# A change to a kernel

A Trainium2 kernel in raw Bass. Each change is traced through the code before it is run; then its result is given, and at the end why.

## The inputs

The reference program's inputs, by name, type and shape:

~~~text
x: float32 [4, 256, 256]
ctx_512: float32 [4, 256, 64]
mask_SxS2_bk1: bool [256, 256]
mask_BxS2_bf0: bool [4, 256]
g_xattn: float32 [2]
g_ffn: float32 [2]
L0_xattn_Wq: float32 [64, 64]
L0_xattn_Wk: float32 [64, 64]
L0_xattn_gamma_raw: float32 []
L0_ffn_gate_up_proj: float32 [4, 256, 512]
L0_ffn_down_proj: float32 [4, 256, 256]
L1_xattn_Wq: float32 [64, 64]
L1_xattn_bq: float32 [64]
L1_xattn_Wk: float32 [64, 64]
L1_xattn_bk: float32 [64]
L1_ffn_gate_w: float32 [256, 64]
L1_ffn_w_gate: float32 [64, 256, 96]
L1_ffn_w_up: float32 [64, 256, 96]
L1_ffn_w_down: float32 [64, 96, 256]
~~~

## The kernel

This version passes the check below. Parts that the changes do not touch are left out, as marked.

~~~python
from contextlib import ExitStack
import concourse.bass as bass
from concourse import mybir
F32 = mybir.dt.float32
U8 = mybir.dt.uint8
BF16 = mybir.dt.bfloat16
F16 = mybir.dt.float16
I32 = mybir.dt.int32
U32 = mybir.dt.uint32
ALU = mybir.AluOpType
ACT = mybir.ActivationFunctionType
P = 128
# ... lines 13 to 15 left out
TOP_K_EXPERTS = 8
MASKED = -1e35
FLOOR = -1e30
REMOVED = -3e38
N_BANKS = 8
BANK = 512
PHASES = 2
CAP = 96
# ... lines 24 to 36 stand in the diff
    C = ctx_in.shape[2]
    NT = B * S // P
    HB = S // P
    NE0, _, GU = gate_up.shape
    I0 = GU // 2
    KC = D // P
    IC = I0 // P
    T = B * S
# ... lines 45 to 48 left out
    ROUNDS = -(-TOPK // 8)
# ... lines 50 to 55 left out
    REGION = -(-(T // PHASES) // CAP) * CAP
    NP = NE // 2
    PAIRS = PHASES * NP
    UNITS = 2 * PAIRS
    HT = NT // PHASES
# ... lines 61 to 70 left out
    Y_MAIN, Y_OVER = NP * 2 * CAP, (-(-(T * TOP_K_EXPERTS) // CAP // 2) * 2 + 2) * CAP
    y_dram = nc.dram_tensor("expert_y", [2 * Y_MAIN + Y_OVER, D], F32, kind="Internal").ap()
    def y_row(p):
        return Y_OVER + pair_of_experts(p) * 2 * CAP + (0 if p < NP else Y_MAIN)
    with ExitStack() as stack:
        def sb(name, shape, dt=F32):
            return stack.enter_context(nc.sbuf_tensor(name, shape, dt))
        def sem(name):
            return stack.enter_context(nc.semaphore(name))
        ident = sb("ident", [P, P])
        xs = sb("xs", [P, NT, D])
# ... lines 82 to 88 left out
        sim = sb("sim", [P, NT, S])
        work = sb("work", [P, NT, S])
        top8 = sb("top8", [P, NT, ROUNDS, 8])
        adj = sb("adj", [P, NT, S])
        scores = sb("scores", [P, NT, S])
        x3 = scores
        mask_s8 = sb("mask_s8", [P, HB, S], U8)
        mask_b8 = sb("mask_b8", [P, B, S], U8)
        pen_s = sb("pen_s", [P, HB, S])
        pen_b = sb("pen_b", [P, B, S])
        pen = sb("pen", [P, NT, S])
# ... lines 100 to 113 left out
        xn = sb("xn", [P, NT, D])
# ... lines 115 to 128 left out
        logits = sb("logits", [P, NT, NE])
        logits_left = sb("logits_left", [P, NT, NE])
# ... lines 131 to 138 left out
        before = sb("before", [P, P], BF16)
# ... lines 140 to 144 left out
        place8 = sb("place8", [P, NT, TOP_K_EXPERTS])
        place_at = sb("place_at", [P, NT, TOP_K_EXPERTS], U32)
        x_rows = sb("x_rows", [P, NT, D])
        empty_rows = sb("empty_rows", [P, 2 * D])
        pick_w = sb("pick_w", [P, NT, TOP_K_EXPERTS])
        n_over = sb("n_over", [P, NR])
        n_over_i = sb("n_over_i", [P, 2, NR], I32)
# ... lines 152 to 154 left out
        region_id = sb("region_id", [P, NR])
        over_y_row = sb("over_y_row", [P, NR])
        pick_over = sb("pick_over", [P, NT, TOP_K_EXPERTS])
        pick_pair = sb("pick_pair", [P, NT, TOP_K_EXPERTS])
# ... lines 159 to 164 stand in the diff
        over_list = sb("over_list", [1, 3, P], I32)
        over_total = sb("over_total", [1, 4], I32)
        def flat(home):
            return home[:].rearrange("p t s -> p (t s)")
        WG, WD = 2 * KC * 2 * I1, 2 * D
        wgu_own = sb("wgu", [P, 1, 7 * WG])
        wd_own = sb("wd", [P, 1, 3 * WD])
        homes = [flat(t) for t in (base, adj, sim, xn, pen, y0_t, xs)]
        wgu_at = [flat(wgu_own)[:, n * WG:(n + 1) * WG] for n in range(7)]
        for home in homes:
            wgu_at += [home[:, n * WG:(n + 1) * WG] for n in range(2)]
        proj_flat, pen_b_flat, wd_flat, ctx_flat = flat(proj_rows), flat(pen_b), flat(wd_own), flat(ctx_rows)
        in_home = [home[0:I1, 2 * WG:2 * WG + WD] for home in homes]
        wd_at = [proj_flat[0:I1, n * WD:(n + 1) * WD] for n in range(8)] + [wd_flat[0:I1, n * WD:(n + 1) * WD] for n in range(3)]
        wd_at += [ctx_flat[0:I1, 0:WD], in_home[0], in_home[1], in_home[2]]
        wd_at += [in_home[3], in_home[4], pen_b_flat[0:I1, 0:WD], in_home[5], pen_b_flat[0:I1, WD:2 * WD], in_home[6]]
        wgu = [w.rearrange("p (h k n) -> p h k n", h=2, k=KC) for w in wgu_at]
        wd = [w.rearrange("p (h d) -> p h d", h=2) for w in wd_at]
# ... lines 183 to 194 stand in the diff
            return over_home[:, cut[-2]:cut[-1]]
        over_x_row = over_buffer(D)[0:CAP]
        over_x_t = over_buffer(KC * CAP).rearrange("p (k c) -> p k c", k=KC)
        over_wgu = over_buffer(KC * 2 * I1).rearrange("p (k n) -> p k n", k=KC)
        over_wd = over_buffer(D)[0:I1]
        over_silu, over_h = over_buffer(CAP)[0:I1], over_buffer(CAP)[0:I1]
        over_y = over_buffer(D)[0:CAP]
        picked_part = over_buffer(TOP_K_EXPERTS * NE).rearrange("p (k n) -> p k n", k=TOP_K_EXPERTS)
        psum = stack.enter_context(nc.psum_tensor("psum", [P, N_BANKS, BANK], F32))
        ld = {n: sem("ld_" + n) for n in ("x", "ctx", "w", "bias", "gates", "ms", "mb", "gu", "down", "router")}
        ident_zero, ident_ready = sem("ident_zero"), sem("ident_ready")
        bank_filled = sem("bank_filled")
        evac = {who: sem(who + "_evac") for who in ("act", "dve")}
        tanh_ready = sem("tanh_ready")
        coef_ready = sem("coef_ready")
        dve_step = sem("dve_step")
        pen_step, pen_ready = sem("pen_step"), sem("pen_ready")
        sig_ready, adj_ready = sem("sig_ready"), sem("adj_ready")
        base_ready = sem("base_ready")
        var_ready, rstd_ready, shift_ready = sem("var_ready"), sem("rstd_ready"), sem("shift_ready")
        top8_ready, rest_ready = sem("top8_ready"), sem("rest_ready")
        ab_ready = sem("ab_ready")
        xn_ready = sem("xn_ready")
        h0_ready = sem("h0_ready")
        ebias_ready, exp_ready, dead_ready = sem("ebias_ready"), sem("exp_ready"), sem("dead_ready")
        l_neg_ready, e_ready, rw_ready = sem("l_neg_ready"), sem("e_ready"), sem("rw_ready")
        consts_ready, rows_ready, rows_cleared = sem("consts_ready"), sem("rows_ready"), sem("rows_cleared")
        x3_ready, x_rows_ready = sem("x3_ready"), sem("x_rows_ready")
        chosen_ready, place_ready = sem("chosen_ready"), sem("place_ready")
        placed_a = [sem(f"placed_a{g}") for g in range(TOP_K_EXPERTS // 2)]
        placed_b = [sem(f"placed_b{b}") for b in range(B // 2)]
        x_landed = [sem(f"x_landed{n}") for n in range(X_RING)]
        w_landed = [sem(f"w_landed{n}") for n in range(W_RING)]
        y_landed = [sem(f"y_landed{n}") for n in range(Y_RING)]
        xt_filled, xt_copied, gu_filled = sem("xt_filled"), sem("xt_copied"), sem("gu_filled")
        silu1_ready, h_ready, y_filled, y_ready = sem("silu1_ready"), sem("h_ready"), sem("y_filled"), sem("y_ready")
        over_diag_ready, over_list_filled, over_ready = sem("over_diag_ready"), sem("over_list_filled"), sem("over_ready")
        over_x, over_w, over_landed = sem("over_x"), sem("over_w"), sem("over_landed")
        over_xt_filled, over_xt_copied, over_gu_filled = sem("over_xt_filled"), sem("over_xt_copied"), sem("over_gu_filled")
        over_silu_ready, over_h_ready = sem("over_silu_ready"), sem("over_h_ready")
# ... lines 235 to 240 stand in the diff
            fills.append((name, engine))
            return len(fills) - 1
        F_CTX, F_PROJ, F_SIM, F_SCORE = {}, {}, {}, {}
        F_CTX[0] = add_fill("ctx", "act")
        F_W = add_fill("w", "dve")
        F_PROJ[0, 0], F_PROJ[1, 0] = add_fill("q0", "act"), add_fill("k0", "dve")
        F_SIM[0], F_SIM[1] = add_fill("sim", "dve"), add_fill("sim", "act")
        F_CTX[1] = add_fill("ctx", "act")
        F_PROJ[0, 1], F_PROJ[1, 1] = add_fill("q0", "act"), add_fill("k0", "act")
        F_SIM[2], F_SIM[3] = add_fill("sim", "act"), add_fill("sim", "act")
# ... lines 251 to 313 left out
        def need(eng, semaphore, n):
            if not (isinstance(n, int) and n <= 0):
                eng.wait_ge(semaphore, n)
        def load_over(eng):
            eng.wait_ge(over_ready, 1)
            return eng.value_load(over_total[0:1, 0:1], min_val=1, max_val=MAX_OVER)
        def load_over_entry(eng, n, j, most):
            return eng.value_load(over_list[0:1, n, bass.ds(j, 1)], min_val=0, max_val=most)
        OVER_XT, OVER_Y, OVER_GU = 6, 6, 7
        def pick_of(n):
# ... lines 324 to 329 stand in the diff
            sp.dma_start(ctx_rows[:], ctx_f).then_inc(ld["ctx"], 16)
            for i, w in enumerate((wq0, wk0, wq1, wk1)):
                sp.dma_start(w_rows[:, i, :], w).then_inc(ld["w"], 16)
            sp.dma_start(bias1[:, 0:1], bq1.rearrange("(c a) -> c a", a=1)).then_inc(ld["bias"], 16)
            sp.dma_start(bias1[:, 1:2], bk1.rearrange("(c a) -> c a", a=1)).then_inc(ld["bias"], 16)
            sp.dma_start(xs[:], x_f).then_inc(ld["x"], 16)
# ... lines 336 to 339 left out
            sp.dma_start(mask_b8[:].rearrange("p b s -> p (b s)"), mask_bs.rearrange("(a b) s -> a (b s)", a=1).to_broadcast([P, B * S])).then_inc(ld["mb"], 16)
# ... lines 341 to 346 left out
            by_pair = rows_dram[0:NR * REGION].rearrange("(e r) d -> e (r d)", e=PAIRS)
            sp.dma_start(by_pair[:, 0:2 * CAP * D].rearrange("e (p n) -> p e n", p=CAP),
                         empty_rows[0:CAP].rearrange("p (a n) -> p a n", a=1).to_broadcast([CAP, PAIRS, 2 * D])).then_inc(rows_cleared, 16)
            def clear_y(first, last):
                part = y_dram[first:last].rearrange("(e p h) d -> p e (h d)", p=CAP, h=2)
                sp.dma_start(part, empty_rows[0:CAP].rearrange("p (a n) -> p a n", a=1).to_broadcast(list(part.shape))).then_inc(y_cleared, 16)
            def load_weights(p):
# ... lines 354 to 360 stand in the diff
            def load_first_rows(p):
                n = p % X_RING
                if p < TOP_K_EXPERTS // 2:
                    sp.wait_ge(placed_a[p], 16 * 2 * HT)
# ... lines 365 to 368 left out
            def load_over_weights(pair, half):
                sp.dma_start(over_wgu.rearrange("p k n -> p (k n)"),
                             w_gate_up[bass.ds(pair, 1), :, bass.ds(half, 1)].rearrange("a p h n -> p (a h n)")).then_inc(over_w, 16)
                sp.dma_start(over_wd, w_down[bass.ds(pair, 1), :, bass.ds(half, 1)].rearrange("a p h d -> p (a h d)")).then_inc(over_w, 16)
            def load_over_rows(first):
                sp.dma_start(over_x_row, rows_dram[bass.ds(first, 2 * CAP)].rearrange("(p h) d -> p h d", h=2)[:, 0]).then_inc(over_x, 16)
            def run_over():
                total_over = load_over(sp)
                with sp.Fori(0, total_over) as j:
                    first_next = load_over_entry(sp, 0, j + 1, NR * REGION)
                    pair_next = load_over_entry(sp, 1, j + 1, NP - 1)
                    half_next = load_over_entry(sp, 2, j + 1, 1)
                    sp.wait_ge(over_xt_filled, j + 1)
                    load_over_rows(first_next)
                    sp.wait_ge(over_y_filled, j + 1)
                    load_over_weights(pair_next, half_next)
                    sp.wait_ge(over_y_ready, j + 2)
                    sp.dma_start(y_dram[bass.ds(j * CAP, CAP)], over_y).then_inc(over_landed, 16)
                return total_over
            emptied(sp, F_SCORE[B - 1])
            for p in range(7):
                load_weights(p)
            clear_y(0, Y_OVER)
            clear_y(y_row(PAIRS - 3), y_row(PAIRS - 1) + 2 * CAP)
            sp.wait_ge(var_ready, layernorm_count(1, B - 1))
            for p in range(7, 13):
                load_weights(p)
            sp.wait_ge(bank_filled, F_XNT[B - 1] + 1)
            for p in range(13, 15):
                load_weights(p)
            sp.wait_ge(bank_filled, F_UP[2 * NE0 - 1] + 1)
            for p in range(X_FIRST):
                load_first_rows(p)
            sp.wait_ge(bank_filled, F_YT[B - 1] + 1)
            sp.wait_ge(ebias_ready, NT)
            for p in range(15, 19):
                load_weights(p)
            sp.wait_ge(x3_ready, NT)
# ... lines 407 to 422 stand in the diff
                sp.dma_start(out_f[:, t], x3[:, t]).then_inc(stored, 16)
            sp.wait_ge(stored, 16 * NT)
            sp.wait_ge(over_x, total_over * 16 + 16)
            sp.wait_ge(over_w, total_over * 32 + 32)
            sp.sem_inc(over_begun, 1)
        @block.gpsimd
        def _(pool):
            pool.memset(ident[:], 0.0).then_inc(ident_zero, 1)
            pool.wait_ge(ident_zero, 1)
            pool.affine_select(out=ident[:], in_=ident[:], compare_op=ALU.not_equal, fill=1.0, base=0,
# ... lines 433 to 449 left out
            pool.tensor_scalar(pen_s[:], mask_s8[:], MASKED, None, ALU.mult).then_inc(pen_step, 1)
# ... lines 451 to 453 left out
            for b in range(B):
                for h in range(HB):
                    pool.tensor_tensor(pen[:, b * HB + h], pen_s[:, h], pen_b[:, b], ALU.add).then_inc(pen_ready, 1)
            def inverse_deviation(n, b):
                tiles, count = span(b), layernorm_count(n, b)
                pool.wait_ge(var_ready, count)
                pool.tensor_tensor(rstd[:, n, tiles], var_eps[:, n, tiles], minus_half[:, tiles], ALU.pow).then_inc(rstd_ready, 1)
                pool.wait_ge(rstd_ready, count)
                pool.tensor_tensor(shift[:, n, tiles], neg_mean[:, n, tiles], rstd[:, n, tiles], ALU.mult).then_inc(shift_ready, 1)
# ... lines 463 to 473 left out
            pool.tensor_scalar(a_scale[:], rstd[:, 0], coef[:, 2:3], 1.0, ALU.mult, ALU.add).then_inc(ab_ready, 1)
# ... lines 475 to 485 left out
            def scatter(t, k, placed):
                pool.indirect_dma_start(rows_dram, bass.IndirectOffsetOnAxis(ap=place_at[:, t, k:k + 1], axis=0),
                                        x_rows[:, t, :], None).then_inc(placed, 16)
            def place_first_half(placed_from, placed_to):
                for n in range(placed_from, placed_to):
                    g, t, k = n // (2 * HT), n // 2 % HT, 2 * (n // (2 * HT)) + n % 2
                    if n < 2 * HT and n % (2 * HB) == 0:
                        pool.wait_ge(rows_cleared, 16)
                        pool.wait_ge(place_ready, n // (2 * HB) + 1)
                        pool.wait_ge(x_rows_ready, HB * (n // (2 * HB) + 1))
# ... lines 496 to 505 left out
            for b in (2, 3):
                pool.wait_ge(place_ready, b + 1)
                pool.wait_ge(x_rows_ready, HB * (b + 1))
# ... lines 509 to 511 left out
            def gather(n):
                t, k = pick_of(n)
                if n >= G_RING:
                    pool.wait_ge(summed, n - G_RING + 1)
                pool.indirect_dma_start(gathered[:, n % G_RING], None, y_dram[0:Y_MAIN + Y_OVER] if t < HT else y_dram,
                                        bass.IndirectOffsetOnAxis(ap=gather_at[:, t, k:k + 1], axis=0)).then_inc(gather_landed[n % G_RING], 16)
            def y_stored(last):
                for p in range(last - Y_RING + 1, last + 1):
                    pool.wait_ge(y_landed[p % Y_RING], 16 * (p // Y_RING + 1))
            y_stored(NP - 1)
            total_over = load_over(pool)
            pool.wait_ge(over_landed, total_over * 16 + 1)
            pool.sem_inc(over_begun, 1)
            pool.wait_ge(dead_ready, B)
# ... lines 526 to 535 stand in the diff
                if i >= N_BANKS:
                    emptied(pe, i - N_BANKS)
            pe.wait_ge(ident_ready, 1)
            def transpose_ctx(half):
                begin(F_CTX[half])
                for t in range(NT // 2):
                    last = pe.transpose(bank(F_CTX[half])[0:C, t * P:(t + 1) * P], ctx_rows[:, half * (NT // 2) + t, :], ident[:])
# ... lines 543 to 580 left out
            def transpose_adj(b):
                i = F_ADJT[b]
                begin(i)
                pe.wait_ge(adj_ready, HB * (b + 1))
# ... lines 585 to 589 left out
            def transpose_normed(fill, rows, ready, b):
                i = fill[b]
                begin(i)
                pe.wait_ge(ready, HB * (b + 1))
# ... lines 594 to 669 left out
            def rank_rows(b):
                i = F_RANK[b]
                begin(i)
                pe.wait_ge(chosen_ready, b + 1)
                for h in range(HB):
                    t = b * HB + h
                    at = bank(i)[:, h * NE:(h + 1) * NE]
# ... lines 677 to 693 left out
            for t in range(NT):
                phase, n = t // (NT // PHASES), t % (NT // PHASES)
# ... lines 696 to 709 left out
            def gate_up1(u):
# ... lines 711 to 714 left out
                need(pe, h_ready, u - 1)
                for part in range(2):
                    for k in range(KC):
                        last = pe.matmul(psum[0:I1, 2 + h, part * CAP:(part + 1) * CAP], wgu[w_slot(p)][:, h, k, part * I1:(part + 1) * I1],
                                         x_slots_t[:, h, k, :], start=k == 0, stop=k == KC - 1)
                last.then_inc(gu_filled, 1)
            def down1(u):
                p, h = u // 2, u % 2
                pe.wait_ge(h_ready, u + 1)
                need(pe, y_ready, u - 1)
                pe.matmul(psum[0:CAP, 4 + h, 0:D], h1_t[:, h], wd[w_slot(p)][:, h], start=True, stop=True).then_inc(y_filled, 1)
            def list_over():
# ... lines 727 to 732 stand in the diff
                    pe.wait_ge(over_x, j * 16 + 16)
                    pe.wait_ge(over_y_ready, j + 1)
                    pe.sem_inc(over_begun, 1)
                    for k in range(KC):
                        last = pe.transpose(psum[:, OVER_XT, k * CAP:(k + 1) * CAP], over_x_row[:, k * P:(k + 1) * P], ident[0:CAP, 0:CAP])
                    last.then_inc(over_xt_filled, 1)
                    pe.wait_ge(over_xt_copied, j + 1)
                    pe.wait_ge(over_w, j * 32 + 32)
                    pe.sem_inc(over_begun, 1)
                    for part in range(2):
                        for k in range(KC):
                            last = pe.matmul(psum[0:I1, OVER_GU, part * CAP:(part + 1) * CAP], over_wgu[:, k, part * I1:(part + 1) * I1],
                                             over_x_t[:, k, :], start=k == 0, stop=k == KC - 1)
                    last.then_inc(over_gu_filled, 1)
                    pe.wait_ge(over_h_ready, j + 1)
                    pe.sem_inc(over_begun, 1)
                    pe.matmul(psum[0:CAP, OVER_Y, KC * CAP:KC * CAP + D], over_h, over_wd, start=True, stop=True).then_inc(over_y_filled, 1)
            transpose_slots(0)
            transpose_slots(1)
# ... lines 752 to 757 stand in the diff
                if u:
                    down1(u - 1)
                if u + 2 < UNITS:
                    transpose_slots(u + 2)
            down1(UNITS - 1)
        @block.scalar
        def _(act):
# ... lines 765 to 791 left out
            for b in range(B):
                emptied(act, F_SIM[b])
                act.activation(adj[:, span(b)], sim[:, span(b)], ACT.Sigmoid).then_inc(sig_ready, 1)
# ... lines 795 to 801 left out
            for t in range(NT):
                act.activation(base[:, t], xs[:, t], ACT.Identity, bias=a_shift[:, t:t + 1], scale=a_scale[:, t:t + 1]).then_inc(base_ready, 1)
            def normalise(n, b):
                act.wait_ge(shift_ready, layernorm_count(n, b))
                for t in tiles_of(b):
                    dst, ready = (x_rows[:, t], x_rows_ready) if n == 3 else (xn[:, t], xn_ready)
                    act.activation(dst, xs[:, t], ACT.Identity, bias=shift[:, n, t:t + 1], scale=rstd[:, n, t:t + 1]).then_inc(ready, 1)
# ... lines 809 to 832 left out
            def copy_logits(b):
                filled(F_LOGIT[b])
                act.copy(logits[:, span(b)].rearrange("p h n -> p (h n)"), bank(F_LOGIT[b])[:, 0:HB * NE]).then_inc(evac["act"], 1)
            def exp_logits(b):
                act.wait_ge(l_neg_ready, b + 1)
                for t in tiles_of(b):
                    act.activation(e_val[:, t], logits[:, t], ACT.Exp, bias=l_neg[:, t:t + 1]).then_inc(e_ready, 1)
            def finish_x3(b):
                act.wait_ge(dead_ready, b + 1)
                for t in tiles_of(b):
                    act.activation(x3[:, t], xs[:, t], ACT.Identity, bias=dead_nan[:, t:t + 1]).then_inc(x3_ready, 1)
# ... lines 844 to 885 left out
            evacuate_xnt(F_XNT2, False, 3)
            exp_logits(2)
            copy_logits(3)
            exp_logits(3)
# ... lines 890 to 895 stand in the diff
                act.activation(silu1[:, u % 2], psum[0:I1, 2 + u % 2, 0:CAP], ACT.Silu).then_inc(silu1_ready, 1)
            def copy_y(u):
                p, h = u // 2, u % 2
                act.wait_ge(y_filled, u + 1)
                if h == 0 and p >= Y_RING:
                    act.wait_ge(y_landed[p % Y_RING], 16 * (p // Y_RING))
                act.copy(y_slots[p % Y_RING][:, h], psum[0:CAP, 4 + h, 0:D]).then_inc(y_ready, 1)
            def run_over():
                total_over = load_over(act)
                act.sem_inc(over_y_ready, 1)
                with act.Fori(0, total_over) as j:
                    act.wait_ge(over_gu_filled, j + 1)
                    act.activation(over_silu, psum[0:I1, OVER_GU, 0:CAP], ACT.Silu).then_inc(over_silu_ready, 1)
                    act.wait_ge(over_y_filled, j + 1)
                    act.wait_ge(over_landed, j * 16 + 1)
                    act.copy(over_y, psum[0:CAP, OVER_Y, KC * CAP:KC * CAP + D]).then_inc(over_y_ready, 1)
            def store_y(p):
                n = p % Y_RING
                act.wait_ge(y_ready, 2 * p + 2)
                if p == NP:
                    act.wait_ge(y_cleared, 32)
                act.dma_start(y_dram[y_row(p):y_row(p) + 2 * CAP].rearrange("(p h) d -> p (h d)", h=2),
                              y_slots[n].rearrange("p h d -> p (h d)")).then_inc(y_landed[n], 16)
            def load_rows(p):
                n = p % X_RING
                if p == X_FIRST:
                    for placed in placed_a:
                        act.wait_ge(placed, 16 * 2 * HT)
                if p == NP:
                    for placed in placed_b:
                        act.wait_ge(placed, 16 * HB * TOP_K_EXPERTS)
# ... lines 927 to 943 left out
        def _(dve):
            steps = [0]
            def link(ins):
                steps[0] += 1
                ins.then_inc(dve_step, 1)
                dve.wait_ge(dve_step, steps[0])
            def filled(i):
                dve.wait_ge(bank_filled, i + 1)
            def statistics(n, b):
                tiles, both = tiles_of(b), span(b)
# ... lines 954 to 960 left out
                dve.tensor_scalar(var_eps[:, n, both], mv[:, n, both, 1], EPS, None, ALU.add).then_inc(var_ready, 1)
# ... lines 962 to 968 left out
            def keep_top(b):
                emptied(dve, F_SIM[b])
                tiles = range(b * HB, (b + 1) * HB)
                for r in range(ROUNDS):
                    for t in tiles:
                        if r:
                            dve.wait_ge(rest_ready, t % HB + 1 + HB * ((ROUNDS - 1) * b + r - 1))
                        dve.max(top8[:, t, r], (work if r else sim)[:, t]).then_inc(top8_ready, 1)
                    if r < ROUNDS - 1:
                        for t in tiles:
                            dve.wait_ge(top8_ready, t % HB + 1 + HB * (ROUNDS * b + r))
# ... lines 980 to 1008 left out
            def masked_scores(b):
                tiles = tiles_of(b)
                dve.wait_ge(rstd_ready, layernorm_count(2, b))
                for t in tiles:
                    last = dve.scalar_tensor_tensor(out=work[:, t], in0=xs[:, t], scalar=mv[:, 2, t, 0:1], in1=scores[:, t],
# ... lines 1014 to 1022 left out
            def add_softmax(b):
                tiles, both = tiles_of(b), span(b)
# ... lines 1025 to 1031 left out
                for t in tiles:
                    last = dve.scalar_tensor_tensor(out=xs[:, t], in0=work[:, t], scalar=inv_sum[:, t:t + 1], in1=xs[:, t],
# ... lines 1034 to 1036 left out
            def choose_experts(b):
                tiles, both = tiles_of(b), span(b)
# ... lines 1039 to 1047 left out
            def place_rows(b):
                tiles, both = tiles_of(b), span(b)
# ... lines 1050 to 1097 left out
            dve.tensor_scalar(n_over[:], bank(F_COUNT)[:, 0:NR], 1.0, -1.0, ALU.max, ALU.add).then_inc(evac["dve"], 1)
            emptied(dve, F_COUNT)
            def list_over(step):
                region, chunk, later, second, pair = (over_of[:, n:n + 1] for n in range(5))
# ... lines 1102 to 1133 left out
                elif step == 9:
                    dve.tensor_scalar(over_diag[:, 0], ident[:], chunk, None, ALU.mult)
                    dve.tensor_scalar(over_diag[:, 1], ident[:], pair, None, ALU.mult)
                    dve.tensor_scalar(over_diag[:, 2], ident[:], second, None, ALU.mult).then_inc(over_diag_ready, 1)
                elif step == 13:
                    dve.wait_ge(over_list_filled, 1)
                    link(dve.tensor_copy(over_list[:].rearrange("p n j -> p (n j)"), psum[0:1, OVER_GU, 0:3 * P]))
                    dve.sem_inc(over_ready, 1)
# ... lines 1142 to 1146 left out
            def router_weights(b, step):
                tiles, both = tiles_of(b), span(b)
                if step == 0:
                    dve.wait_ge(e_ready, tiles.stop)
                    dve.wait_ge(chosen_ready, b + 1)
                    for t in tiles:
                        last = dve.scalar_tensor_tensor(out=e_val[:, t], in0=chosen[:, t], scalar=1.0, in1=e_val[:, t], op0=ALU.mult,
                                                        op1=ALU.mult, accum_out=e_sum[:, t:t + 1])
                    link(last)
                elif step == 1:
                    link(dve.reciprocal(e_scale[:, both], e_sum[:, both]))
                    link(dve.tensor_scalar(e_scale[:, both], e_scale[:, both], tg[:, 3:4], None, ALU.mult))
                else:
                    dve.tensor_tensor(rw[:, both], e_val[:, both], e_scale[:, both].rearrange("p (t a) -> p t a", a=1).to_broadcast([P, HB, NE]),
                                      ALU.mult).then_inc(rw_ready, 1)
            def find_picks(t, step):
                def of_picks(row):
                    return row.rearrange("p (a n) -> p a n", a=1).to_broadcast([P, TOP_K_EXPERTS, NE])
                if step == 0:
                    at = place8[:, t].rearrange("p (k a) -> p k a", a=1).to_broadcast([P, TOP_K_EXPERTS, NE])
                    link(dve.tensor_tensor(picked, of_picks(place[:, t]), at, ALU.is_equal))
                elif step == 1:
                    link(dve.tensor_tensor(picked_part, picked, of_picks(rw[:, t]), ALU.mult))
                elif step == 2:
                    link(dve.tensor_reduce(pick_w[:, t], picked_part, mybir.AxisListType.X, ALU.add))
                elif step == 3:
# ... lines 1173 to 1179 stand in the diff
                elif step == 1:
# ... lines 1181 to 1186 stand in the diff
                    link(dve.tensor_scalar(pick_int[:], pick_int[:], 1, None, ALU.arith_shift_right))
                    link(dve.tensor_tensor(pick_over[:], pick_over[:], pick_int[:], ALU.add))
                elif step == 4:
                    link(dve.scalar_tensor_tensor(out=pick_pair[:], in0=pick_pair[:], scalar=-2.0 * (REGION - CAP), in1=place8[:], op0=ALU.mult, op1=ALU.add))
                    dve.tensor_scalar(pick_pair[:, 0:HT], pick_pair[:, 0:HT], -1.0 - Y_MAIN + Y_OVER, None, ALU.add)
                    link(dve.tensor_scalar(pick_pair[:, HT:NT], pick_pair[:, HT:NT], -1.0 + Y_MAIN + Y_OVER, None, ALU.add))
                elif step == 5:
                    link(dve.tensor_tensor(pick_over[:], pick_over[:], pick_pair[:], ALU.subtract))
                elif step == 6:
                    link(dve.scalar_tensor_tensor(out=pick_over[:], in0=pick_slot[:], scalar=2.0 * CAP, in1=pick_over[:], op0=ALU.is_gt, op1=ALU.mult))
                    dve.tensor_tensor(gather_at[:], pick_pair[:], pick_over[:], ALU.add).then_inc(gather_at_ready, 1)
            def add_pick(n):
                t, k = pick_of(n)
                dve.wait_ge(gather_landed[n % G_RING], 16 * (n // G_RING + 1))
                need(dve, summed, n - HT + 1)
# ... lines 1202 to 1210 stand in the diff
                dve.wait_ge(xt_filled, u + 1)
                need(dve, gu_filled, u - 1)
                dve.tensor_copy(x_slots_t[:, u % 2].rearrange("p k n -> p (k n)"), psum[:, u % 2, 0:KC * CAP]).then_inc(xt_copied, 1)
            def up_times_silu1(u):
                dve.wait_ge(silu1_ready, u + 1)
                need(dve, y_filled, u - 1)
                dve.tensor_tensor(h1_t[:, u % 2], silu1[:, u % 2], psum[0:I1, 2 + u % 2, CAP:2 * CAP], ALU.mult).then_inc(h_ready, 1)
            def run_over():
                total_over = load_over(dve)
                with dve.Fori(0, total_over) as j:
                    dve.wait_ge(over_xt_filled, j + 1)
                    dve.tensor_copy(over_x_t.rearrange("p k n -> p (k n)"), psum[:, OVER_XT, 0:KC * CAP]).then_inc(over_xt_copied, 1)
                    dve.wait_ge(over_silu_ready, j + 1)
                    dve.tensor_tensor(over_h, over_silu, psum[0:I1, OVER_GU, CAP:2 * CAP], ALU.mult).then_inc(over_h_ready, 1)
            copy_slots_t(0)
            copy_slots_t(1)
            for u in range(UNITS):
                if u == 2 * OVER_AFTER:
                    run_over()
# ... lines 1230 to 1247 stand in the diff
def kernel(**inputs):
    import numpy as _np
    import concourse.bacc as _bacc
    from concourse import mybir as _mybir
# ... lines 1252 to 1275 left out
~~~

## The check

Each version is built for the chip and then run in the instruction-level simulator with its race detector on. The run must end, and the outputs must be finite and agree with the reference within bounds. A version can fail by a data race, a semaphore race, a deadlock, NaN or inf, wrong values, a read of memory that it has not written, or a refusal by the build. The simulator fills memory that was never written with NaN and refuses most reads of bytes that still belong to an earlier tile. The race detector takes semaphore waits and drains, with what follows from them, as order. Queue order serves between TensorE's matmuls and transposes, except in the row-tile case below; on another engine it does not order a compute instruction's write after an earlier compute instruction's read, whatever the distance. It also counts as data races, when nothing orders them, two engines on one PSUM bank and 32-partition quadrant, reads included; two matmuls from different row tiles of one tiling mode into one bank and quadrant; and two Pool instructions in which different Q7 cores both read or both write the same 16 partitions, the cores being counted from each operand's start partition. A wait on an engine's compute instruction covers its earlier compute instructions. Most reads of SBUF or PSUM bytes last written under another tensor's name are refused, padding included.

## Change 1, to the kernel above

~~~diff
--- before.py
+++ after.py
@@ -24,13 +24,14 @@
 W_RING = 21
 X_RING = 8
 X_FIRST = 12
-Y_RING = 4
+Y_RING = 8
 G_RING = 8
-OVER_AFTER = 36
+OVER_AFTER = 30
 LIST_AT = 13
+LAST_AT = 21
+SUM_FROM = 78
 PAIR_FACTOR = 1821
 PAIR_SHIFT = 14
-SUM_FROM = 88
 def gated_layers_kernel(nc, x, ctx_in, mask_ss, mask_bs, g_xattn, g_ffn, wq0, wk0, gamma_raw, gate_up, down,
                         wq1, bq1, wk1, bk1, router_w, w_gate_up, w_down, out):
     B, S, D = x.shape
@@ -159,6 +160,9 @@
         pick_slot = sb("pick_slot", [P, NT, TOP_K_EXPERTS])
         pick_int = sb("pick_int", [P, NT, TOP_K_EXPERTS], I32)
         gather_at = sb("gather_at", [P, NT, TOP_K_EXPERTS], U32)
+        last_pair = sb("last_pair", [P, TOP_K_EXPERTS])
+        last_pair_of = sb("last_pair_of", [TOP_K_EXPERTS, 1])
+        pairs_needed = sb("pairs_needed", [1, TOP_K_EXPERTS], I32)
         over_of = sb("over_of", [P, 8])
         over_of_i = sb("over_of_i", [P, 2], I32)
         over_diag = sb("over_diag", [P, 3, P])
@@ -183,12 +187,15 @@
         x_home = gu_w[:].rearrange("p e k n -> p (e k n)")
         x_slots = [x_home[0:CAP, n * 2 * D:(n + 1) * 2 * D].rearrange("p (h d) -> p h d", h=2) for n in range(X_RING)]
         y_home = down_w[:].rearrange("p e i d -> p (e i d)")
-        y_slots = [y_home[0:CAP, n * 2 * D:(n + 1) * 2 * D].rearrange("p (h d) -> p h d", h=2) for n in range(Y_RING)]
+        y_at = [y_home[0:CAP, n * 2 * D:(n + 1) * 2 * D] for n in range(4)]
+        y_at += [flat(t)[0:CAP] for t in (logits, logits_left, pen_s)] + [top8[:].rearrange("p t r e -> p (t r e)")[0:CAP, 0:2 * D]]
+        y_slots = [y.rearrange("p (h d) -> p h d", h=2) for y in y_at]
         x_slots_t = flat(silu0)[:, 0:2 * KC * CAP].rearrange("p (n k c) -> p n k c", n=2, k=KC)
         silu1 = flat(up0)[0:I1, 0:2 * CAP].rearrange("p (n c) -> p n c", n=2)
         h1_t = flat(up0)[0:I1, 2 * CAP:4 * CAP].rearrange("p (n c) -> p n c", n=2)
         picked = h0_t[:].rearrange("p n i t -> p (n i t)").rearrange("p (k n) -> p k n", k=TOP_K_EXPERTS)
         gathered = flat(work).rearrange("p (n d) -> p n d", n=G_RING)
+        late_homes = [flat(t).rearrange("p (n d) -> p n d", n=G_RING) for t in (sim, xn, pen, xs)]
         over_home, cut = flat(xn_t), [0]
         def over_buffer(n):
             cut.append(cut[-1] + n)
@@ -235,6 +242,9 @@
         over_y_filled, over_y_ready, over_begun = sem("over_y_filled"), sem("over_y_ready"), sem("over_begun")
         y_cleared, gather_at_ready, summed = sem("y_cleared"), sem("gather_at_ready"), sem("summed")
         gather_landed = [sem(f"gather_landed{n}") for n in range(G_RING)]
+        late_landed = [sem(f"late_landed{n}") for n in range(TOP_K_EXPERTS - 1 + HT)]
+        last_ready, last_turned, last_found, last_row = sem("last_ready"), sem("last_turned"), sem("last_found"), sem("last_row")
+        pairs_ready, y_done = sem("pairs_ready"), sem("y_done")
         stored = sem("stored")
         fills = []
         def add_fill(name, engine):
@@ -324,6 +334,8 @@
             phase, m = n // (HT * TOP_K_EXPERTS), n % (HT * TOP_K_EXPERTS)
             return phase * HT + m % HT, (TOP_K_EXPERTS - 1 - m // HT)
         PICKS = NT * TOP_K_EXPERTS
+        def late_sem(k, t):
+            return late_landed[TOP_K_EXPERTS - 1 - k + (t - HT if k == 0 else 0)]
         block = stack.enter_context(nc.Block())
         @block.sync
         def _(sp):
@@ -354,7 +366,7 @@
                 if NP <= p < NP + W_RING:
                     return
                 n, e = w_slot(p), pair_of_experts(p)
-                if p >= W_RING:
+                if p >= NP:
                     sp.wait_ge(y_filled, 2 * (p - W_RING) + 2)
                 sp.dma_start(wgu[n].rearrange("p h k n -> p (h k n)"), w_gate_up[e].rearrange("p h n -> p (h n)")).then_inc(w_landed[n], 16)
                 sp.dma_start(wd[n].rearrange("p h d -> p (h d)"), w_down[e].rearrange("p h d -> p (h d)")).then_inc(w_landed[n], 16)
@@ -407,16 +419,22 @@
             sp.wait_ge(x_rows_ready, NT)
             for p in range(19, W_RING):
                 load_weights(p)
-            for p in range(W_RING, PAIRS):
-                if p == NP:
-                    for placed in placed_b:
-                        sp.wait_ge(placed, 16 * HB * TOP_K_EXPERTS)
-                    load_over_rows(0)
-                    load_over_weights(0, 0)
-                    sp.sem_inc(over_landed, 1)
-                    sp.wait_ge(y_cleared, 32)
-                    total_over = run_over()
+            for p in range(W_RING, NP):
+                sp.wait_ge(y_filled, 2 * (2 * (p - W_RING) + 1))
                 load_weights(p)
+            for placed in placed_b:
+                sp.wait_ge(placed, 16 * HB * TOP_K_EXPERTS)
+            load_over_rows(0)
+            load_over_weights(0, 0)
+            sp.sem_inc(over_landed, 1)
+            sp.wait_ge(y_cleared, 32)
+            total_over = run_over()
+            for q in range(NP, PAIRS):
+                p = NP + W_RING + (q - NP) // 2
+                if (q - NP) % 2 == 0 and p < PAIRS:
+                    load_weights(p)
+                sp.wait_ge(y_landed[q % Y_RING], 16 * (q // Y_RING + 1))
+                sp.sem_inc(y_done, 1)
             for n in [HT * TOP_K_EXPERTS - HT + t for t in range(HT)] + [PICKS - HT + t for t in range(HT)]:
                 t = pick_of(n)[0]
                 sp.wait_ge(summed, n + 1)
@@ -526,10 +544,18 @@
             pool.wait_ge(gather_at_ready, 1)
             for n in range(PICKS // 2):
                 gather(n)
-            for n in range(PICKS // 2, PICKS):
-                if n % (2 * HT) == 0:
-                    y_stored(PAIRS - 4 + (n - PICKS // 2) // (2 * HT))
-                gather(n)
+            def gather_late(k):
+                pairs = pool.value_load(pairs_needed[0:1, k:k + 1], min_val=1, max_val=NP)
+                pool.wait_ge(y_done, pairs)
+                pool.sem_inc(over_begun, 1)
+                for t in range(HT, NT):
+                    n = HT * (TOP_K_EXPERTS - 1 - k) + t - HT
+                    pool.indirect_dma_start(late_homes[n // G_RING][:, n % G_RING], None, y_dram,
+                                            bass.IndirectOffsetOnAxis(ap=gather_at[:, t, k:k + 1], axis=0)).then_inc(late_sem(k, t), 16)
+            pool.wait_ge(pairs_ready, 1)
+            pool.wait_ge(y_filled, 2 * (NP + W_RING))
+            for k in reversed(range(TOP_K_EXPERTS)):
+                gather_late(k)
         @block.tensor
         def _(pe):
             def begin(i):
@@ -727,6 +753,13 @@
                 pe.wait_ge(over_diag_ready, 1)
                 pe.matmul(psum[:, OVER_GU, 0:3 * P], ones_f[:], over_diag[:].rearrange("p n j -> p (n j)"),
                           start=True, stop=True).then_inc(over_list_filled, 1)
+            def turn_last_pairs():
+                pe.wait_ge(last_ready, 1)
+                pe.transpose(psum[0:TOP_K_EXPERTS, OVER_GU, 0:P], last_pair[:], ident[:]).then_inc(last_turned, 1)
+            def last_pairs_row():
+                pe.wait_ge(last_found, 1)
+                pe.matmul(psum[0:1, OVER_GU, 0:TOP_K_EXPERTS], last_pair_of[:], ident[0:TOP_K_EXPERTS, 0:TOP_K_EXPERTS],
+                          start=True, stop=True).then_inc(last_row, 1)
             def run_over():
                 total_over = load_over(pe)
                 with pe.Fori(0, total_over) as j:
@@ -752,6 +785,10 @@
             for u in range(UNITS):
                 if u == LIST_AT:
                     list_over()
+                if u == LAST_AT:
+                    turn_last_pairs()
+                if u == LAST_AT + 3:
+                    last_pairs_row()
                 if u == 2 * OVER_AFTER:
                     run_over()
                 gate_up1(u)
@@ -890,6 +927,9 @@
             finish_x3(3)
             act.preload_act_table(ACT.Silu)
             act.wait_ge(h0_ready, 2 * NE0)
+            act.wait_ge(chosen_ready, B)
+            act.wait_ge(adj_ready, NT)
+            act.wait_ge(pen_ready, NT)
             def silu_gate(u):
                 act.wait_ge(gu_filled, u + 1)
                 need(act, h_ready, u - 1)
@@ -1173,7 +1213,7 @@
                     link(dve.tensor_tensor(picked_part, picked, of_picks(over_y_row[:, NE:NR] if t < HT else over_y_row[:, 0:NE]), ALU.mult))
                 else:
                     link(dve.tensor_reduce(pick_over[:, t], picked_part, mybir.AxisListType.X, ALU.add))
-            def find_y_rows(step):
+            def find_pairs(step):
                 if step == 0:
                     link(dve.tensor_scalar(pick_int[:], place_at[:].bitcast(I32), 7, None, ALU.arith_shift_right))
                     link(dve.tensor_scalar(pick_int[:], pick_int[:], PAIR_FACTOR, None, ALU.mult))
@@ -1181,6 +1221,15 @@
                     link(dve.tensor_scalar(pick_int[:], pick_int[:], PAIR_SHIFT, None, ALU.arith_shift_right))
                     link(dve.tensor_copy(pick_pair[:], pick_int[:]))
                 elif step == 2:
+                    dve.tensor_reduce(last_pair[:], pick_pair[:, HT:NT].rearrange("p t k -> p k t"), mybir.AxisListType.X, ALU.max).then_inc(last_ready, 1)
+                elif step == 5:
+                    dve.wait_ge(last_turned, 1)
+                    dve.tensor_reduce(last_pair_of[:], psum[0:TOP_K_EXPERTS, OVER_GU, 0:P], mybir.AxisListType.X, ALU.max).then_inc(last_found, 1)
+                elif step == 9:
+                    dve.wait_ge(last_row, 1)
+                    dve.tensor_scalar(pairs_needed[:], psum[0:1, OVER_GU, 0:TOP_K_EXPERTS], 1.0, None, ALU.add).then_inc(pairs_ready, 1)
+            def find_y_rows(step):
+                if step == 2:
                     link(dve.scalar_tensor_tensor(out=pick_slot[:], in0=pick_pair[:], scalar=-2.0 * REGION, in1=place8[:], op0=ALU.mult, op1=ALU.add))
                     link(dve.tensor_scalar(pick_int[:], pick_slot[:], -1.0, None, ALU.add))
                 elif step == 3:
@@ -1202,9 +1251,17 @@
                 dve.scalar_tensor_tensor(out=x3[:, t], in0=gathered[:, n % G_RING], scalar=pick_w[:, t, k:k + 1], in1=x3[:, t],
                                          op0=ALU.mult, op1=ALU.add).then_inc(summed, 1)
             LIST_FROM = 1
-            WEIGHTS_FROM = LIST_FROM + 14
+            PAIRS_FROM = LIST_FROM + 14
+            WEIGHTS_FROM = PAIRS_FROM + 10
             FIND_FROM = WEIGHTS_FROM + 3 * B
             ROWS_FROM = FIND_FROM + 5 * NT
+            def add_late_pick(n):
+                t, k = pick_of(n)
+                m = n - PICKS // 2
+                dve.wait_ge(late_sem(k, t), 16 if k == 0 else 16 * HT)
+                need(dve, summed, n - HT + 1)
+                dve.scalar_tensor_tensor(out=x3[:, t], in0=late_homes[m // G_RING][:, m % G_RING], scalar=pick_w[:, t, k:k + 1], in1=x3[:, t],
+                                         op0=ALU.mult, op1=ALU.add).then_inc(summed, 1)
             dve.wait_ge(h0_ready, 2 * NE0)
             dve.wait_ge(x3_ready, NT)
             def copy_slots_t(u):
@@ -1230,18 +1287,20 @@
                 up_times_silu1(u)
                 if u + 2 < UNITS:
                     copy_slots_t(u + 2)
-                if LIST_FROM <= u < WEIGHTS_FROM:
+                if LIST_FROM <= u < PAIRS_FROM:
                     list_over(u - LIST_FROM)
+                elif PAIRS_FROM <= u < WEIGHTS_FROM:
+                    find_pairs(u - PAIRS_FROM)
                 elif WEIGHTS_FROM <= u < FIND_FROM:
                     router_weights((u - WEIGHTS_FROM) // 3, (u - WEIGHTS_FROM) % 3)
                 elif FIND_FROM <= u < ROWS_FROM:
                     find_picks((u - FIND_FROM) // 5, (u - FIND_FROM) % 5)
-                elif ROWS_FROM <= u < ROWS_FROM + 7:
-                    find_y_rows(u - ROWS_FROM)
+                elif ROWS_FROM <= u < ROWS_FROM + 5:
+                    find_y_rows(2 + u - ROWS_FROM)
                 if SUM_FROM <= u < SUM_FROM + PICKS // 2:
                     add_pick(u - SUM_FROM)
             for n in range(PICKS // 2, PICKS):
-                add_pick(n)
+                add_late_pick(n)
 _INS = ["x", "ctx_512", "mask_SxS2_bk1", "mask_BxS2_bf0", "g_xattn", "g_ffn", "L0_xattn_Wq", "L0_xattn_Wk",
         "L0_xattn_gamma_raw", "L0_ffn_gate_up_proj", "L0_ffn_down_proj", "L1_xattn_Wq", "L1_xattn_bq", "L1_xattn_Wk",
         "L1_xattn_bk", "L1_ffn_gate_w"]
~~~

### Trace

1. The diff in order.
- Constants: `Y_RING` 4→8, `OVER_AFTER` 36→30, new `LAST_AT = 21`, `SUM_FROM` 88→78.
- New SBUF tensors `last_pair`, `last_pair_of`, `pairs_needed`.
- `y_slots` 4..7 go into `logits`, `logits_left`, `pen_s`, `top8`; `late_homes` are views of `sim`, `xn`, `pen`, `xs`.
- New semaphores `late_landed`, `last_*`, `pairs_ready`, `y_done`.
- SP: paced weight loads, `y_done` increments.
- Pool: `gather_late`.
- PE: `turn_last_pairs`, `last_pairs_row` in bank 7.
- ACT: three more waits before the unit loop.
- DVE: `find_pairs` split out of `find_y_rows`, `add_late_pick`, shifted step positions.

2. Shapes. `placed_b` has B//2 entries, and `for b in (2, 3)` and `finish_x3(3)` give B = 4. `PAIR_FACTOR`/2^14 after a shift by 7 divides by 9·128 = 1152 = 2·REGION, so REGION = 576. With CAP = 96, T/2 lies in 481..576. T is a multiple of B·128 = 512, so T = 1024, S = 256, HB = 2, NT = 8, HT = 4, PICKS = 64. `gathered` splits NT·S = 2048 by 8, so D = 256 and KC = 2. The old sums ran through unit 119, so UNITS is at least 120. NE = 64 fits `logits` holding 2·D = 512 per partition, giving NP = 32, PAIRS = 64, UNITS = 128.

3. Constants and the Y ring. Can ACT overwrite `logits` while it is still read? Slot 4 is first written by `copy_y(8)`, after `y_filled` 9, which needs `h_ready` 9. DVE's work before its loop is covered by that. ACT's own `exp_logits` reads precede its silu instructions, which DVE waits on before `h_ready`. `pen_s` is covered by the new `pen_ready` wait. Reuse waits `16 * (p // Y_RING)`, for p = 8 it is 16, so pair 0 has landed. This closes.

4. PE/DVE exchange in bank 7. `PAIRS_FROM` = 15. DVE increments `last_ready` at unit 17, waits `last_turned` at unit 20, and waits `last_row` at unit 24. PE transposes at the start of unit 21, after finishing unit 20's `gate_up1` and `transpose_slots(22)`, so DVE reaches its unit-20 wait and PE proceeds. At unit 24 PE needs `last_found` from DVE unit 20. The earlier list read of bank 7 was at DVE unit 14, before `last_ready`. The transpose [128,8]→[8,128] and the matmul [8,1]·[8,8]→[1,8] are legal shapes. No cycle here.

5. SP loads. p = 21 waits `y_filled` 2, p = 22 waits 6, p = 31 waits 42; all are at or above the old 2(p−21)+2, and pair 31 is first used at unit 62. `run_over` on PE is at unit 60, after that. In phase 1, p = 53 goes at q = 32, p = 58 at q = 42, p = 63 at q = 52, each before its use. `y_landed[q % 8]` cannot be advanced by store q+8 before q has landed, since `copy_y` waits for it. This closes.

6. Late gathers and sums. `gather_late(7)` has n 0..3 in `sim`; `gather_late(0)` has n 28..31 in `xs`. `late_sem` runs 0..6 for k = 7..1 with 64 expected, and 7..10 for k = 0 with 16 expected. `add_late_pick(32)` gives t = 4, k = 7, m = 0; pick 63 gives t = 7, k = 0, m = 31. The indices agree. Home reuse waits `y_filled` 106, pairs through 52. Which slots pairs 53..63 take rests on `w_slot`, which is left out, so this stays open.

7. The gather source is the whole `y_dram`, but only `Y_OVER` and the last three pairs are cleared. At `y_filled` 106, pairs 53..60 may be neither stored nor cleared. If the simulator checks the whole source view rather than the indexed rows, that is a never-written read. The printed code suggests but does not settle it. It matters only if the run gets there.

8. DVE schedule positions. LIST_FROM = 1, PAIRS_FROM = 15, WEIGHTS_FROM = 15 + 10 = 25, FIND_FROM = 25 + 3·4 = 37, ROWS_FROM = 37 + 5·8 = 77. `elif ROWS_FROM <= u < ROWS_FROM + 5: find_y_rows(2 + u - ROWS_FROM)` runs step 2 at unit 77, step 3 at 78, step 4 at 79, step 5 at 80, step 6 at 81. Only step 6 has `.then_inc(gather_at_ready, 1)`. Before the change the positions were 15, 27, 67, with step 6 at 73 and sums from 88.

9. Does the first sum come after that? `if SUM_FROM <= u < SUM_FROM + PICKS // 2: add_pick(u - SUM_FROM)` fires at unit 78 with n = 0. `add_pick(0)` executes `dve.wait_ge(gather_landed[0], 16)`. The only increments of `gather_landed[0]` come from `gather(0)` and its later ring users, all on Pool after `pool.wait_ge(gather_at_ready, 1)`. That increment stands at unit 81 in the same DVE stream, behind the blocked wait.

10. Is there another source for either semaphore? Late gathers use `late_landed`, and no other printed line increments `gather_at_ready`. DVE therefore stops at unit 78 with `gather_at_ready` = 0; Pool stops on it; PE stops soon after for `h_ready`, and ACT for `gu_filled` or `y_filled`. No schedule avoids this, since it is a wait ahead of its own cause on one in-order stream.

11. Weighing. The cycle of steps 8–10 is certain and occurs at unit 78, before the late gathers of steps 6 and 7 (unit 106 and beyond). The new bank-7 exchange and the Y ring hold up. The forecast is a hang, with DVE waiting on `gather_landed[0]` and Pool on `gather_at_ready`.

Verdict before the run: it deadlocks (chance of passing: 3 in 100).

### Result

The version deadlocked.

~~~text
DeadlockException: Deadlock detected!
simulate(): machine quiescent with 7 timeline(s) still parked — deadlock:
  Core 0: DVE waits for PL, PL waits for DVE.
  The program has branches, so an instruction said to be still to come may never run.
  Core 0: DVE is stuck at I-5668 (TensorScalarPtr, kernel.py:1251): gather_landed0 (Sem211) is 0 and must be >= 16. PL I-752 (DMACopy, kernel.py:534) would add 16, but comes 1 instruction after I-751, where PL is stuck; 3 more instructions would add to it.
  Core 0: PL is stuck at I-751 (RegisterMove, just before kernel.py:534): gather_at_ready (Sem209) is 0 and must be >= 1. DVE I-5700 (TensorTensor, kernel.py:1246) would add 1, but comes 22 instructions after I-5668, where DVE is stuck.
  Core 0: SP is stuck at I-312 (EventSemaphore, just before kernel.py:371): y_landed7 (Sem186) is 64 and must be >= 80. ACT I-3967 (DMACopy, kernel.py:957) would add 16, but comes 6 instructions after I-3957, where ACT is stuck; 3 more instructions would add to it.
  Core 0: ACT is stuck at I-3957 (TensorCopy, kernel.py:942): y_filled (Sem192) is 79 and must be >= 80. PE I-2507 (Matmult, kernel.py:751) would add 1, but comes 1 instruction after I-2506, where PE is stuck; 48 more instructions would add to it.
  Core 0: PE is stuck at I-2506 (EventSemaphore, just before kernel.py:751): h_ready (Sem191) is 79 and must be >= 80. DVE I-5671 (TensorTensor, kernel.py:1274) would add 1, but comes 2 instructions after I-5668, where DVE is stuck; 48 more instructions would add to it.
~~~

## Trying a fix

Steps 8 to 10 of the trace found this fault: DVE's wait for `gather_landed0` at 16 precedes its own `gather_at_ready` increment, on which PL waits. The line at fault is `SUM_FROM = 78`; sums may start no earlier than unit 81. The patch also widens the clear that step 7 doubts.

~~~diff
--- before.py
+++ after.py
@@ -30,5 +30,5 @@
 LIST_AT = 13
 LAST_AT = 21
-SUM_FROM = 78
+SUM_FROM = 82
 PAIR_FACTOR = 1821
 PAIR_SHIFT = 14
@@ -402,5 +402,5 @@
                 load_weights(p)
             clear_y(0, Y_OVER)
-            clear_y(y_row(PAIRS - 3), y_row(PAIRS - 1) + 2 * CAP)
+            clear_y(Y_OVER + Y_MAIN, Y_OVER + 2 * Y_MAIN)
             sp.wait_ge(var_ready, layernorm_count(1, B - 1))
             for p in range(7, 13):
~~~

With 82, step 6 of `find_y_rows` at unit 81 precedes the first sum, and 32 sums end at unit 113, inside 128. The late gathers may start while later pairs are unstored; the wider clear gives every second-phase row of `y_dram` a value, and `store_y(NP)` already waits for `y_cleared` at 32. The remaining risk is a race in the late gathers or the reused homes, whose slots rest on the left-out `w_slot`. Chance of passing: 77 in 100.

The patched version passed the check.

The run confirms that the cycle is gone when the first sum waits in unit 82; the patched version was not run on a chip. The patch cures the fault. It gives up starting the sums in unit 78, still ahead of the old 88. The wider clear, all 32 pairs of phase 1 instead of three, was not tested alone, so its need is unproven. It changes no wait and no semaphore count, so it is the new `SUM_FROM` that ends the cycle. Finishing `find_y_rows` in unit 78 or earlier should also mend it.

## Why change 1 failed

The rule comes from the code: a wait that precedes its only cause on one in-order stream never ends, even when the cause runs through another engine. The earlier order was safe because step 6 ran in unit 73, ahead of the sums from 88.

A chip would hang too (not run): the Trainium skill's PSUM page calls the VectorE queue strict FIFO, and its page on debugging hangs names unsatisfiable waits as a cause.

The trace in hindsight. Steps 8 to 10 decided it, and their numbers recount correctly.

Step 5 is loose in "`run_over` on PE is at unit 60, after that". It holds of the count 42 that the load of pair 31 waits for, but not of that pair's first use: 60 precedes 62. The load order still holds.

Step 6 left slot reuse open on the unprinted `w_slot`; the patched version passes with those homes unchanged. Step 7 left open how the source view is checked. The pass does not settle that, because the patched version also clears every row of phase 1.

To carry over. When a change inserts steps into a per-unit schedule or moves a consumer earlier, compute the unit of the last producer step and of the first wait that depends on it through another engine. The producer step must come first in the stream; if both fall in one unit, the order of the code inside the unit decides.
